# A change to a kernel

A Trainium2 kernel in Tile for eight cores. Each change is traced through the code before it is run; then its result is given, and at the end why.

## The inputs

From the reference program:

~~~python
kernel_name = 'mk_prb_d1_jaxref_r8_c0c512'
~~~

The reference program's inputs, by name, type and shape, before any split over the cores:

~~~text
L0_attn_hidden_states: bfloat16 [2, 512, 512]
L0_attn_qkv_w: bfloat16 [12288, 512]
L0_attn_out_w: bfloat16 [512, 4096]
L0_attn_gate_w: bfloat16 [4096, 512]
L0_attn_norm_w: bfloat16 [4096]
L0_ffn_W_base: bfloat16 [512, 512]
L0_ffn_b_base: bfloat16 [512]
L0_ffn_W_router: bfloat16 [8, 512]
L0_ffn_A: bfloat16 [8, 16, 512]
L0_ffn_B: bfloat16 [8, 512, 16]
~~~

## The kernel

This version passes the check below.

~~~python
import ml_dtypes
import numpy as np
from contextlib import ExitStack
import concourse.bass as bass
from concourse import mybir
F32 = mybir.dt.float32
BF16 = mybir.dt.bfloat16
AF = mybir.ActivationFunctionType
ALU = mybir.AluOpType
GROUPS = [list(range(8))]
ALL = ("core_a", "core_b", "hbm")
PIECES = [
    (0, (0, 1, 2, 3), 0, 512),
    (1, (0,), 0, 512),
    (1, (1,), 0, 512),
    (1, (2,), 0, 512),
    (1, (3,), 0, 256),
    (1, (3,), 256, 512),
]
ZP = [(0, (0, 1, 2, 3)), (1, (0, 1)), (1, (2, 3))]
def input_shard_spec():
    return {
        "L0_attn_qkv_w": (ALL, None),
        "L0_attn_gate_w": (ALL, None),
        "L0_attn_out_w": (None, ALL),
        "L0_attn_norm_w": (ALL,),
    }
def _slopes():
    h = np.arange(32, dtype=np.float64) + 1.0
    base = 1.0 / 2.0 ** (8.0 / 32)
    factor = 1.0 - 1 / (31 + 1e-05) + 1e-05
    return (base**h) * factor
def _decay_table():
    d = np.arange(256)[None, :] - np.arange(128)[:, None]
    e = np.exp(-_slopes()[None, :, None] * np.maximum(d, 0)[:, None, :]) * (d >= 0)[:, None, :]
    e = np.concatenate([e, e[:, :, 0:128]], axis=2)
    e = e.reshape(128, 8, 4, 384).transpose(1, 0, 2, 3)
    return np.ascontiguousarray(e).astype(ml_dtypes.bfloat16)
def _chunk_table():
    sl = _slopes().reshape(8, 1, 4, 1)
    qd = np.exp(-sl * (np.arange(256) + 1.0))
    qd = np.broadcast_to(qd, (8, 128, 4, 256)).reshape(8, 128, 1024)
    m = 128 * np.arange(2)[None, None, :, None] + np.arange(128)[None, :, None, None]
    kd = np.exp(-sl.reshape(8, 1, 1, 4) * (255.0 - m)).reshape(8, 128, 8)
    return np.concatenate([qd, kd], axis=2).astype(ml_dtypes.bfloat16)
def kernel(tc, ins, outs):
    nc = tc.nc
    x = ins["L0_attn_hidden_states"]
    qkv_w, gate_w = ins["L0_attn_qkv_w"], ins["L0_attn_gate_w"]
    out_w, norm_w = ins["L0_attn_out_w"], ins["L0_attn_norm_w"]
    W_base, b_base = ins["L0_ffn_W_base"], ins["L0_ffn_b_base"]
    W_router, A, B = ins["L0_ffn_W_router"], ins["L0_ffn_A"], ins["L0_ffn_B"]
    out = outs[0]
    decay_dram = nc.inline_tensor(_decay_table(), name="decay")
    chunk_dram = nc.inline_tensor(_chunk_table(), name="chunk")
    rp = np.arange(128) % 16
    sel_np = np.zeros((128, 2, 32), ml_dtypes.bfloat16)
    sel_np[np.arange(128), 0, rp] = 1.0
    sel_np[np.arange(128), 1, 16 + rp] = 1.0
    sel_dram = nc.inline_tensor(sel_np.reshape(128, 64), name="selmat")
    with ExitStack() as ctx:
        cst = ctx.enter_context(tc.tile_pool(name="cst", bufs=1))
        wk = ctx.enter_context(tc.tile_pool(name="wk", bufs=2))
        ps = ctx.enter_context(
            tc.tile_pool(name="ps", bufs=2, space=bass.MemoryType.PSUM)
        )
        ctx.enter_context(tc.manual_schedule())
        BUFS = {"proj": 3, "sc": 2, "at": 2, "misc": 1}
        def psum(shape, dt, tag, name):
            return ps.tile(shape, dt, name=name, tag=tag, bufs=BUFS[tag])
        xt = [cst.tile([128, 512], BF16, name=f"xt{i}") for i in range(4)]
        xt2 = [cst.tile([128, 2, 512], BF16, name=f"xu{i}") for i in range(2)]
        W = cst.tile([128, 4, 4, 384], BF16, name="W")
        gT = cst.tile([128, 4, 512], BF16, name="gT")
        owT = cst.tile([128, 4, 512], BF16, name="owT")
        wbT = cst.tile([128, 4, 512], BF16, name="wbT")
        AT = cst.tile([128, 4, 128], BF16, name="AT")
        T = cst.tile([128, 4, 384], BF16, name="T")
        QK = cst.tile([128, 1032], BF16, name="QK")
        nc.sync.dma_start(out=xt[0][:], in_=x[0, 0:128, :])
        tiny = cst.tile([128, 1], F32, name="tiny")
        warm = cst.tile([128, 512], BF16, name="warm")
        nc.vector.memset(tiny[:], 0.0)
        nc.vector.memset(warm[:], 1.0)
        for j in range(1, 4):
            nc.scalar.dma_start(out=xt[j][:], in_=x[0, 128 * j : 128 * j + 128, :])
        nc.scalar.activation(tiny[:], tiny[:], AF.Silu)
        for h in range(4):
            n = 256 if h < 2 else 384
            nc.sync.dma_start_transpose(W[:, :, h, 0:n], qkv_w[384 * h : 384 * h + n, :])
        for i in range(2):
            nc.sync.dma_start(
                out=xt2[i][:],
                in_=x[1, 256 * i : 256 * i + 256, :].rearrange("(t p) c -> p t c", p=128),
            )
        pid = nc.sync.partition_id()
        nc.sync.dma_start(
            out=T[:], in_=decay_dram[bass.ds(pid, 1)].rearrange("o p h c -> (o p) h c")
        )
        for h in range(2):
            r = 384 * h + 256
            nc.sync.dma_start_transpose(W[:, :, h, 256:384], qkv_w[r : r + 128, :])
        nc.sync.dma_start(
            out=QK[:], in_=chunk_dram[bass.ds(pid, 1)].rearrange("o p c -> (o p) c")
        )
        nc.sync.dma_start_transpose(gT[:], gate_w[:, :])
        xo = cst.tile([128, 512], BF16, name="xo")
        sel = cst.tile([128, 2, 32], BF16, name="sel")
        nw = cst.tile([128, 4], BF16, name="nw")
        bb = cst.tile([128, 512], BF16, name="bb")
        wr = cst.tile([8, 512], BF16, name="wr")
        bn = cst.tile([128, 4, 8, 16], BF16, name="bn")
        BT = cst.tile([128, 4, 128], BF16, name="BT")
        with nc.allow_non_contiguous_dma(reason="small"):
            nc.sync.dma_start(out=nw[:], in_=norm_w[:].rearrange("(h p) -> p h", p=128))
        def own_loads():
            for b in range(2):
                nc.sync.dma_start(
                    out=xo[64 * b : 64 * b + 64, :],
                    in_=x[b].rearrange("(j s p) c -> s j p c", j=4, s=8)[
                        bass.ds(pid, 1)
                    ].rearrange("s j p c -> (s j) p c"),
                )
        def bn_loads():
            with nc.allow_non_contiguous_dma(reason="small"):
                for ob in range(4):
                    nc.gpsimd.dma_start(
                        out=bn[:, ob],
                        in_=B[:, 128 * ob : 128 * ob + 128, :].rearrange("e p r -> p e r"),
                    )
        def late_loads():
            nc.sync.dma_start(out=wr[:], in_=W_router[:, :])
            nc.sync.dma_start(
                out=sel[:], in_=sel_dram[:, :].rearrange("p (a m) -> p a m", a=2)
            )
            with nc.allow_non_contiguous_dma(reason="small"):
                nc.sync.dma_start(
                    out=bb[:],
                    in_=b_base[:].rearrange("(o c) -> o c", o=1).broadcast_to([128, 512]),
                )
            nc.sync.dma_start_transpose(AT[:], A[:, :, :].rearrange("e r d -> (e r) d"))
            nc.sync.dma_start_transpose(wbT[:], W_base[:, :])
            nc.sync.dma_start_transpose(BT[:], bn[:].rearrange("p o e r -> p (o e r)"))
        ident = cst.tile([128, 128], BF16, name="ident")
        nc.gpsimd.affine_select(
            out=ident[:], in_=warm[:, 0:128], pattern=[[-1, 128]],
            compare_op=ALU.is_equal, fill=0.0, base=0, channel_multiplier=1,
        )
        mhalf = cst.tile([128, 1], F32, name="mhalf")
        nc.vector.memset(mhalf[:], -0.5)
        pwm = psum([128, 512], F32, "misc", "pwarm")
        NW = 8
        for i in range(NW):
            nc.tensor.matmul(
                pwm[:], warm[:, 0:128], warm[:], start=(i == 0), stop=(i == NW - 1)
            )
        xnT = [cst.tile([128, 4, 512], BF16, name=f"xnT{b}") for b in range(2)]
        xoT = cst.tile([128, 4, 128], BF16, name="xoT")
        def ln_stats(t):
            st = wk.tile([128, 6], F32, name="st", bufs=9)
            mv = wk.tile([128, 2], F32, name="mv", bufs=9)
            rs = wk.tile([128, 1], F32, name="rs", bufs=9)
            ve = wk.tile([128, 1], F32, name="ve", bufs=9)
            nc.vector.bn_stats(st[:], t)
            nc.vector.bn_aggr(mv[:], st[:])
            nc.gpsimd.tensor_scalar(ve[:], mv[:, 1:2], 1e-5, None, op0=ALU.add)
            nc.gpsimd.tensor_tensor(rs[:], ve[:], mhalf[:], op=ALU.pow)
            return mv, rs
        def ln_norm(t, mr):
            mv, rs = mr
            xn = wk.tile([128, 512], BF16, name="xn", bufs=9)
            nc.vector.tensor_scalar(
                xn[:], t, mv[:, 0:1], rs[:], op0=ALU.subtract, op1=ALU.mult
            )
            return xn
        def transp(xn, dest):
            pt = psum([128, 4, 128], BF16, "at", "pt")
            for k in range(4):
                nc.tensor.transpose(pt[:, k], xn[:, 128 * k : 128 * k + 128], ident[:])
            nc.scalar.copy(dest, pt[:])
        q, v, s_ = {}, {}, {}
        tg = [cst.tile([128, 4, 512], F32, name=f"tg{b}") for b in range(2)]
        def proj_T(b, lhs, dest, func, scale):
            p = psum([128, 512], F32, "proj", "pp")
            for k in range(4):
                nc.tensor.matmul(
                    p[:], lhs(k), xnT[b][:, k], start=(k == 0), stop=(k == 3)
                )
            nc.scalar.activation(dest, p[:], func, scale=scale)
        def proj_v(b, j):
            p = psum([128, 4, 128], F32, "proj", "pv")
            for k in range(4):
                nc.tensor.matmul(
                    p[:], xnT[b][:, k, 128 * j : 128 * j + 128],
                    W[:, k, :, 256:384],
                    start=(k == 0), stop=(k == 3),
                )
            r = cst.tile([128, 4, 128], BF16, name=f"v{b}{j}")
            nc.scalar.activation(r[:], p[:], AF.Silu)
            v[b, j] = r
        KT = {
            (b, i): cst.tile([128, 2, 2, 256], BF16, name=f"K{b}{i}")
            for b in range(2) for i in range(2)
        }
        def kk(b, h, t):
            return KT[b, h // 2][:, t // 256, h % 2, t % 256 : t % 256 + 128]
        def silu_qk(b, h, o, p):
            if o == 0:
                q[b, h] = cst.tile([128, 512], BF16, name=f"q{b}{h}")
                nc.scalar.activation(q[b, h][:], p[:], AF.Silu)
            else:
                nc.scalar.activation(
                    KT[b, h // 2][:, :, h % 2], p[:].rearrange("p (a c) -> p a c", a=2), AF.Silu
                )
        def proj_qk(b, h, o):
            p = psum([128, 512], F32, "proj", "pp")
            for k in range(4):
                nc.tensor.matmul(
                    p[:], W[:, k, h, o : o + 128], xnT[b][:, k], start=(k == 0), stop=(k == 3)
                )
            silu_qk(b, h, o, p)
        def proj_q(b, h):
            proj_qk(b, h, 0)
            q_dec(b, h)
        def proj_k(b, h):
            proj_qk(b, h, 128)
        def proj_g(b, h):
            proj_T(
                b, lambda k: gT[:, k, 128 * h : 128 * h + 128], tg[b][:, h], AF.Tanh, 0.5
            )
        def score(b, h, *chunks):
            for c in chunks:
                p = psum([128, 384], F32, "sc", "psc")
                t = 256 * c
                nc.tensor.matmul(
                    p[:, 0:256], kk(b, h, t), q[b, h][:, t : t + 256],
                    start=True, stop=True,
                )
                nc.tensor.matmul(
                    p[:, 256:384], kk(b, h, t + 128),
                    q[b, h][:, t + 128 : t + 256], start=True, stop=True,
                )
                s = wk.tile([128, 384], BF16, name=f"s{c}", tag=f"s{c}", bufs=8)
                nc.vector.tensor_tensor(s[:], p[:], T[:, h], op=ALU.mult)
                s_[b, c, h] = s
        kt, vd, qd, KV = {}, {}, {}, {}
        def k_tok(b, i):
            kt[b, i] = cst.tile([128, 4, 128], BF16, name=f"kt{b}{i}")
            nc.sync.dma_start_transpose(
                kt[b, i][:], KT[b, i][:, 0].rearrange("p h c -> p (h c)")
            )
        def q_dec(b, h):
            qd[b, h] = cst.tile([128, 256], BF16, name=f"qd{b}{h}")
            nc.gpsimd.tensor_tensor(
                qd[b, h][:], q[b, h][:, 256:512], QK[:, 256 * h : 256 * h + 256], op=ALU.mult
            )
        def v_dec(b, j):
            vd[b, j] = cst.tile([128, 4, 128], BF16, name=f"vd{b}{j}")
            nc.gpsimd.tensor_tensor(
                vd[b, j][:], v[b, j][:],
                QK[:, 1024 + 4 * j : 1028 + 4 * j]
                .rearrange("p (h o) -> p h o", o=1)
                .broadcast_to([128, 4, 128]),
                op=ALU.mult,
            )
        def state(b):
            p = psum([128, 4, 128], F32, "proj", "pkv")
            for h in range(4):
                for j in range(2):
                    nc.tensor.matmul(
                        p[:, h], kt[b, h // 2][:, 2 * (h % 2) + j], vd[b, j][:, h], start=(j == 0), stop=(j == 1)
                    )
            KV[b] = cst.tile([128, 4, 128], BF16, name=f"KV{b}")
            nc.scalar.copy(KV[b][:], p[:])
        y, sq, pa_ = {}, {}, {}
        def av(b, i, tag="at", hs=(0, 1, 2, 3)):
            n = len(hs)
            pa = psum([128, n, 128], F32, tag, "pa")
            for h in hs:
                c = i // 2
                ops = [(v[b, 2 * c][:, h], s_[b, c, h][:, 128 * (i % 2) : 128 * (i % 2) + 128])]
                if i % 2:
                    ops.append((v[b, i][:, h], s_[b, c, h][:, 256:384]))
                if c:
                    r = 128 * (i % 2)
                    ops.append((KV[b][:, h], qd[b, h][:, r : r + 128]))
                for m, (lt, rh) in enumerate(ops):
                    nc.tensor.matmul(
                        pa[:, h - hs[0]], lt, rh, start=(m == 0), stop=(m == len(ops) - 1)
                    )
            if hs[0] == 0:
                y[b, i] = wk.tile([128, 4, 128], BF16, name="y", bufs=4)
                sq[b, i] = wk.tile([128, 4, 128], BF16, name="sq", bufs=4)
            hr = slice(hs[0], hs[0] + n)
            nc.vector.scalar_tensor_tensor(
                y[b, i][:, hr], tg[b][:, hr, 128 * i : 128 * i + 128], 1.0, pa[:],
                op0=ALU.add, op1=ALU.mult,
            )
            pa_[b, i, hs[0]] = pa, hr
        pq_ = {}
        def square(b, i, h0=0):
            pa, hr = pa_[b, i, h0]
            nc.scalar.activation(sq[b, i][:, hr], pa[:], AF.Square)
        def ssq(b, i):
            if i == 0:
                pq_[b] = psum([128, 4], F32, "misc", "pq")
            for h in range(4):
                nc.tensor.matmul(
                    pq_[b][:, i : i + 1], sq[b, i][:, h], warm[:, 0:1],
                    start=(h == 0), stop=(h == 3),
                )
        ow2 = cst.tile([128, 4, 512], BF16, name="ow2")
        nwf = cst.tile([128, 4], F32, name="nwf")
        def prep_ow():
            nc.vector.tensor_scalar(nwf[:], nw[:], 32.0, None, op0=ALU.mult)
            for h in range(4):
                nc.vector.tensor_scalar(
                    ow2[:, h], owT[:, h], nwf[:, h : h + 1], None, op0=ALU.mult
                )
        NE = range(len(PIECES))
        SH = [[128, len(js), hi - lo] for _, js, lo, hi in PIECES]
        po = [cst.tile(SH[e], BF16, name=f"po{e}") for e in NE]
        rc = [cst.tile(SH[e], BF16, name=f"rc{e}") if e else None for e in NE]
        rd = cst.tile([64, 512], BF16, name="rd")
        ev = [cst.tile(SH[e], BF16, name=f"ev{e}") for e in NE]
        zs = [cst.tile([128, len(js)], F32, name=f"zs{z}") for z, (_, js) in enumerate(ZP)]
        zrows = [slice(64 * b + 16 * js[0], 64 * b + 16 * js[-1] + 16) for b, js in ZP]
        zrt = [cst.tile([128, 8], F32, name=f"zr{z}") for z in range(len(ZP))]
        zr = [zrt[z][zrows[z], :] for z in range(len(ZP))]
        def outproj(b, j, c0=0, c1=512, tag="proj", eng="act"):
            for e, (pb, js, lo, hi) in enumerate(PIECES):
                if pb == b and j in js and lo <= c0 and c1 <= hi:
                    break
            p = psum([128, c1 - c0], F32, tag, "po")
            for h in range(4):
                nc.tensor.matmul(
                    p[:], y[b, j][:, h], ow2[:, h, c0:c1], start=(h == 0), stop=(h == 3)
                )
            dst = po[e][:, js.index(j), c0 - lo : c1 - lo]
            if eng == "act":
                nc.scalar.copy(dst, p[:])
            else:
                nc.vector.tensor_copy(dst, p[:])
        base = cst.tile([128, 512], F32, name="base")
        F = {}
        def ffn_a():
            wrT = wk.tile([128, 4, 8], BF16, name="wrT")
            p = psum([128, 4, 8], BF16, "proj", "pwr")
            for k in range(4):
                nc.tensor.transpose(p[:, k], wr[:, 128 * k : 128 * k + 128], ident[:8, :8])
            nc.vector.tensor_copy(wrT[:], p[:])
            F["wrT"] = wrT
        def ffn_b():
            ph = psum([128, 136], F32, "proj", "phl")
            for k in range(4):
                nc.tensor.matmul(
                    ph[:, 128:136], xoT[:, k], F["wrT"][:, k], start=(k == 0), stop=(k == 3)
                )
            for k in range(4):
                nc.tensor.matmul(ph[:, 0:128], xoT[:, k], AT[:, k], start=(k == 0), stop=(k == 3))
            lg = wk.tile([128, 8], F32, name="lg")
            hh = wk.tile([128, 128], F32, name="hh")
            nc.vector.tensor_copy(lg[:], ph[:, 128:136])
            nc.vector.tensor_copy(hh[:], ph[:, 0:128])
            mx = wk.tile([128, 8], F32, name="mx")
            ix = wk.tile([128, 8], mybir.dt.uint32, name="ix")
            nc.vector.max(out=mx[:], in_=lg[:])
            nc.vector.max_index(out=ix[:], in_max=mx[:], in_values=lg[:])
            ixf = wk.tile([128, 2], F32, name="ixf")
            nc.vector.tensor_copy(ixf[:], ix[:, 0:2])
            df = wk.tile([128, 1], F32, name="df")
            nc.vector.tensor_tensor(df[:], mx[:, 0:1], mx[:, 1:2], op=ALU.subtract)
            th = wk.tile([128, 1], F32, name="th")
            nc.scalar.activation(th[:], df[:], AF.Tanh, scale=0.5)
            io8 = wk.tile([128, 8], F32, name="io8")
            nc.gpsimd.iota(
                io8[:], pattern=[[1, 8]], base=0, channel_multiplier=0,
                allow_small_or_imprecise_dtypes=True,
            )
            xb = wk.tile([128, 512], F32, name="xb")
            nc.gpsimd.tensor_tensor(xb[:], xo[:], bb[:], op=ALU.add)
            F.update(th=th, io8=io8, xb=xb, hh=hh, ixf=ixf)
        def ffn_c():
            w12 = wk.tile([128, 2], F32, name="w12")
            nc.vector.tensor_scalar(w12[:, 0:1], F["th"][:], 1.0, None, op0=ALU.add)
            nc.vector.tensor_scalar(
                w12[:, 1:2], F["th"][:], -1.0, 1.0, op0=ALU.mult, op1=ALU.add
            )
            cb = wk.tile([128, 2, 8], F32, name="cb")
            for i in range(2):
                nc.vector.tensor_scalar(
                    cb[:, i], F["io8"][:], F["ixf"][:, i : i + 1], w12[:, i : i + 1],
                    op0=ALU.is_equal, op1=ALU.mult,
                )
            cmb = wk.tile([128, 8], F32, name="cmb")
            nc.vector.tensor_tensor(cmb[:], cb[:, 0], cb[:, 1], op=ALU.add)
            hw = wk.tile([128, 8, 16], BF16, name="hw")
            nc.vector.tensor_tensor(
                hw[:], F["hh"][:].rearrange("p (e r) -> p e r", e=8),
                cmb[:].rearrange("p (e o) -> p e o", o=1).broadcast_to([128, 8, 16]),
                op=ALU.mult,
            )
            F["hw"] = hw
        def ffn_d():
            pw = psum([128, 128], BF16, "proj", "pw")
            nc.tensor.transpose(pw[:], F["hw"][:].rearrange("p e r -> p (e r)"), ident[:])
            hwT = wk.tile([128, 128], BF16, name="hwT")
            nc.vector.tensor_copy(hwT[:], pw[:])
            pf = psum([128, 512], F32, "proj", "pf")
            for k in range(4):
                nc.tensor.matmul(pf[:], xoT[:, k], wbT[:, k], start=(k == 0), stop=False)
            nc.tensor.matmul(pf[:], hwT[:], BT[:].rearrange("p o c -> p (o c)"), start=False, stop=True)
            nc.vector.tensor_tensor(base[:], pf[:], F["xb"][:], op=ALU.add)
        rr = [cst.tile([128, 1], F32, name=f"rr{b}") for b in range(2)]
        def z_send(z):
            b, js = ZP[z]
            nc.vector.tensor_scalar(
                zs[z][:], pq_[b][:, js[0] : js[-1] + 1], 4096 * 1e-5 / 8, None, op0=ALU.add
            )
            s = SEMS.pop(0)
            inc = cc.remote_dma_broadcast_einops(
                zr[z], zs[z][:], remote_sem=s,
                rearrange="R (S p) j -> S (j p) R", sizes={"p": 16},
            )
            cc.wait_inc(s, inc, acquire=[zr[z]])
        def z_finish(z):
            b, js = ZP[z]
            o = zrows[z]
            ms = wk.tile([128, 1], F32, name="ms")
            nc.vector.tensor_reduce(
                ms[o, :], zr[z], axis=mybir.AxisListType.X, op=ALU.add
            )
            nc.gpsimd.tensor_tensor(rr[b][o, :], ms[o, :], mhalf[o, :], op=ALU.pow)
        def a2a(e):
            s = SEMS.pop(0)
            inc = cc.remote_dma_broadcast_einops(
                rc[e][:], po[e][:], remote_sem=s,
                rearrange="R (S p) j c -> S (R p) j c", sizes={"p": 16},
            )
            cc.wait_inc(s, inc, acquire=[rc[e][:]])
        res = [cst.tile([128, SH[e][2]], BF16, name=f"res{e}") for e in NE]
        def reduce(e, tag="sc"):
            b, js, c0, c1 = PIECES[e]
            lo, hi = 64 * b + 32 * (js[0] // 2), 64 * b + 32 * (js[-1] // 2) + 32
            pr = psum([128, c1 - c0], F32, tag, "pr")
            for g in range(2):
                o = slice(64 * b + 32 * g, 64 * b + 32 * g + 32)
                use = [j for j in js if j // 2 == g]
                for n, j in enumerate(use):
                    nc.tensor.matmul(
                        pr[o, :], sel[:, j % 2], rc[e][:, js.index(j)],
                        start=(n == 0), stop=(n == len(use) - 1),
                    )
            o = slice(lo, hi)
            nc.vector.scalar_tensor_tensor(
                res[e][o, :], pr[o, :], rr[b][o, 0:1], base[o, c0:c1],
                op0=ALU.mult, op1=ALU.add,
            )
        def scatter0():
            s = SEMS.pop(0)
            inc = cc.remote_dma_broadcast_einops(
                rd[:], po[0][:], remote_sem=s, op=ALU.add,
                reduce="R (S p) j c -> S (j p) c", sizes={"p": 16},
            )
            cc.wait_inc(s, inc, acquire=[rd[:]], acquire_for_writing=[po[0][:]])
        def reduce0():
            nc.vector.scalar_tensor_tensor(
                res[0][0:64, :], rd[:], rr[0][0:64, 0:1], base[0:64, :],
                op0=ALU.mult, op1=ALU.add,
            )
        def gather(e, eng=None):
            b, js, c0, c1 = PIECES[e]
            r0 = 64 * b + 16 * js[0]
            s = SEMS.pop(0)
            inc = cc.remote_dma_broadcast_einops(
                ev[e][:], res[e][r0 : r0 + 16 * len(js), :], remote_sem=s,
                repeat="R (j p) c -> S (R p) j c", sizes={"p": 16},
            )
            cc.wait_inc(s, inc, acquire=[ev[e][:]])
            if eng is not False:
                store(e, eng)
        def store(e, eng=None):
            b, js, c0, c1 = PIECES[e]
            (eng or nc.sync).dma_start(
                out=out[b, 128 * js[0] : 128 * js[-1] + 128, c0:c1].rearrange(
                    "(j q) c -> q j c", q=128
                ),
                in_=ev[e][:],
            )
        pqk = {}
        pqk[0, 0] = psum([128, 512], F32, "proj", "pp")
        pqk[0, 128] = psum([128, 512], F32, "proj", "pp")
        pqk[1, 0] = psum([128, 512], F32, "proj", "pp")
        pqk[1, 128] = psum([128, 512], F32, "sc", "pp2")
        def qk_tile(j):
            c = slice(128 * j, 128 * j + 128)
            for (h, o), p in pqk.items():
                for k in range(4):
                    nc.tensor.matmul(
                        p[:, c], W[:, k, h, o : o + 128], xnT[0][:, k, c],
                        start=(k == 0), stop=(k == 3),
                    )
        mr = {}
        mr[0] = ln_stats(xt[0][:])
        mr[1] = ln_stats(xt[1][:])
        transp(ln_norm(xt[0][:], mr[0]), xnT[0][:, :, 0:128])
        mr[2] = ln_stats(xt[2][:])
        transp(ln_norm(xt[1][:], mr[1]), xnT[0][:, :, 128:256])
        qk_tile(0)
        mr[3] = ln_stats(xt[3][:])
        transp(ln_norm(xt[2][:], mr[2]), xnT[0][:, :, 256:384])
        qk_tile(1)
        transp(ln_norm(xt[3][:], mr[3]), xnT[0][:, :, 384:512])
        qk_tile(2)
        qk_tile(3)
        for (h, o), p in pqk.items():
            silu_qk(0, h, o, p)
        XB = [xt2[0][:, 0], xt2[0][:, 1], xt2[1][:, 0], xt2[1][:, 1]]
        m = [ln_stats(t) for t in XB]
        for i in range(4):
            nc.sync.dma_start_transpose(
                xnT[1][:, :, 128 * i : 128 * i + 128], ln_norm(XB[i], m[i])[:]
            )
        nc.sync.dma_start_transpose(owT[:], out_w[:, :])
        bn_loads()
        q_dec(0, 0)
        q_dec(0, 1)
        proj_q(0, 2)
        proj_k(0, 2)
        score(0, 0, 0, 1)
        proj_q(0, 3)
        score(0, 1, 0)
        proj_k(0, 3)
        k_tok(0, 0)
        k_tok(0, 1)
        own_loads()
        late_loads()
        score(0, 1, 1)
        proj_v(0, 0)
        v_dec(0, 0)
        score(0, 2, 0)
        proj_v(0, 1)
        v_dec(0, 1)
        score(0, 2, 1)
        proj_v(0, 2)
        score(0, 3, 0)
        proj_v(0, 3)
        score(0, 3, 1)
        for h in range(4):
            proj_g(0, h)
        prep_ow()
        mo = ln_stats(xo[:])
        proj_k(1, 0)
        av(0, 0)
        av(0, 1)
        state(0)
        nc.sync.dma_start_transpose(xoT[:], ln_norm(xo[:], mo)[:])
        proj_k(1, 1)
        k_tok(1, 0)
        square(0, 0)
        square(0, 1)
        outproj(0, 0)
        proj_k(1, 2)
        ssq(0, 0)
        av(0, 2)
        outproj(0, 1)
        square(0, 2)
        av(0, 3)
        ssq(0, 1)
        proj_k(1, 3)
        k_tok(1, 1)
        square(0, 3)
        ssq(0, 2)
        outproj(0, 2)
        proj_q(1, 0)
        ssq(0, 3)
        outproj(0, 3)
        proj_q(1, 1)
        score(1, 0, 0)
        seen = cst.tile([1, 8], BF16, name="seen")
        for i, t in enumerate((wbT, BT, xoT, AT, owT, xnT[1], kt[0, 1], kt[1, 1])):
            nc.gpsimd.tensor_copy(seen[:, i : i + 1], t[0:1, 0, 0:1])
        with tc.collective(
            replica_groups=GROUPS, shared_outs=[rd[:], zr[0]], shared_ins=[po[0][:]], sems=2
        ) as cc:
            SEMS = list(cc.sems)
            z_send(0)
            scatter0()
            proj_q(1, 2)
            score(1, 0, 1)
            score(1, 1, 0)
            ffn_a()
            proj_q(1, 3)
            score(1, 1, 1)
            ffn_b()
            score(1, 2, 0)
            proj_v(1, 0)
            v_dec(1, 0)
            score(1, 2, 1)
            z_finish(0)
            ffn_c()
            proj_v(1, 1)
            v_dec(1, 1)
            score(1, 3, 0)
            proj_g(1, 0)
            score(1, 3, 1)
            ffn_d()
            proj_g(1, 1)
            state(1)
        with tc.collective(
            replica_groups=GROUPS,
            shared_outs=[t[:] for t in rc[1:] + ev] + zr[1:],
            sems=len(ZP) + 2 * len(PIECES) - 2,
        ) as cc:
            SEMS = list(cc.sems)
            reduce0()
            gather(0)
            proj_g(1, 2)
            proj_g(1, 3)
            av(1, 0)
            av(1, 1)
            square(1, 0)
            square(1, 1)
            proj_v(1, 2)
            outproj(1, 0)
            ssq(1, 0)
            ssq(1, 1)
            z_send(1)
            a2a(1)
            proj_v(1, 3)
            z_finish(1)
            outproj(1, 1)
            a2a(2)
            reduce(1)
            gather(1)
            av(1, 2)
            square(1, 2)
            av(1, 3, "sc", (0, 1))
            square(1, 3, 0)
            av(1, 3, "sc", (2, 3))
            square(1, 3, 2)
            reduce(2, "at")
            gather(2, False)
            outproj(1, 2, 0, 256)
            outproj(1, 2, 256, 512)
            ssq(1, 2)
            ssq(1, 3)
            z_send(2)
            a2a(3)
            outproj(1, 3, 0, 256)
            a2a(4)
            outproj(1, 3, 256, 512)
            a2a(5)
            store(2, nc.scalar)
            z_finish(2)
            for e in (3, 4, 5):
                reduce(e)
                gather(e, nc.scalar if e == 3 else nc.sync)
~~~

## The check

Each version is built for the chip and then run in the instruction-level simulator with its race detector on. The run must end, and the outputs must be finite and agree with the reference within bounds. A version can fail by a data race, a semaphore race, a deadlock, NaN or inf, wrong values, a read of memory that it has not written, or a refusal by the build. The simulator fills memory that was never written with NaN and refuses most reads of bytes that still belong to an earlier tile. Tile gives a tile its slot at its first write; tiles of one tag take their slots in the order in which the code first writes them, while other ready work may be reordered; a deadlock over slots is found when the kernel is built.

## Change 1, to the kernel above

~~~diff
--- before.py
+++ after.py
@@ -301,13 +301,22 @@
         def square(b, i, h0=0):
             pa, hr = pa_[b, i, h0]
             nc.scalar.activation(sq[b, i][:, hr], pa[:], AF.Square)
+        sa = {}
+        def sumh(b, i):
+            hf = wk.tile([128, 2, 128], BF16, name="hf", bufs=4)
+            nc.vector.tensor_tensor(hf[:], sq[b, i][:, 0:2], sq[b, i][:, 2:4], op=ALU.add)
+            sa[b, i] = hf
         def ssq(b, i):
             if i == 0:
                 pq_[b] = psum([128, 4], F32, "misc", "pq")
-            for h in range(4):
-                nc.tensor.matmul(
-                    pq_[b][:, i : i + 1], sq[b, i][:, h], warm[:, 0:1],
-                    start=(h == 0), stop=(h == 3),
+            src = sa.get((b, i))
+            n = 4 if src is None else 2
+            if src is None:
+                src = sq[b, i]
+            for h in range(n):
+                nc.tensor.matmul(
+                    pq_[b][:, i : i + 1], src[:, h], warm[:, 0:1],
+                    start=(h == 0), stop=(h == n - 1),
                 )
         ow2 = cst.tile([128, 4, 512], BF16, name="ow2")
         nwf = cst.tile([128, 4], F32, name="nwf")
@@ -320,8 +329,10 @@
         NE = range(len(PIECES))
         SH = [[128, len(js), hi - lo] for _, js, lo, hi in PIECES]
         po = [cst.tile(SH[e], BF16, name=f"po{e}") for e in NE]
-        rc = [cst.tile(SH[e], BF16, name=f"rc{e}") if e else None for e in NE]
-        rd = cst.tile([64, 512], BF16, name="rd")
+        rc = [cst.tile(SH[e], BF16, name=f"rc{e}") if e > 2 else None for e in NE]
+        RD = [slice(0, 64), slice(64, 80), slice(80, 96)]
+        rd = [cst.tile([128, 512], BF16, name=f"rd{e}") for e in range(3)]
+        nc.gpsimd.memset(rd[2][64:96, :], 0.0)
         ev = [cst.tile(SH[e], BF16, name=f"ev{e}") for e in NE]
         zs = [cst.tile([128, len(js)], F32, name=f"zs{z}") for z, (_, js) in enumerate(ZP)]
         zrows = [slice(64 * b + 16 * js[0], 64 * b + 16 * js[-1] + 16) for b, js in ZP]
@@ -456,16 +467,18 @@
                 res[e][o, :], pr[o, :], rr[b][o, 0:1], base[o, c0:c1],
                 op0=ALU.mult, op1=ALU.add,
             )
-        def scatter0():
+        def scatter(e):
             s = SEMS.pop(0)
             inc = cc.remote_dma_broadcast_einops(
-                rd[:], po[0][:], remote_sem=s, op=ALU.add,
+                rd[e][RD[e], :], po[e][:], remote_sem=s, op=ALU.add,
                 reduce="R (S p) j c -> S (j p) c", sizes={"p": 16},
             )
-            cc.wait_inc(s, inc, acquire=[rd[:]], acquire_for_writing=[po[0][:]])
-        def reduce0():
+            cc.wait_inc(s, inc, acquire=[rd[e][RD[e], :]], acquire_for_writing=[po[e][:]])
+        def finish_rows(e):
+            b = PIECES[e][0]
+            o = (slice(0, 64), slice(64, 80), slice(64, 96))[e]
             nc.vector.scalar_tensor_tensor(
-                res[0][0:64, :], rd[:], rr[0][0:64, 0:1], base[0:64, :],
+                res[e][o, :], rd[e][o, :], rr[b][o, 0:1], base[o, :],
                 op0=ALU.mult, op1=ALU.add,
             )
         def gather(e, eng=None):
@@ -517,20 +530,24 @@
             silu_qk(0, h, o, p)
         XB = [xt2[0][:, 0], xt2[0][:, 1], xt2[1][:, 0], xt2[1][:, 1]]
         m = [ln_stats(t) for t in XB]
-        for i in range(4):
+        def b1_norm(i):
             nc.sync.dma_start_transpose(
                 xnT[1][:, :, 128 * i : 128 * i + 128], ln_norm(XB[i], m[i])[:]
             )
-        nc.sync.dma_start_transpose(owT[:], out_w[:, :])
+        b1_norm(0)
+        b1_norm(1)
         bn_loads()
         q_dec(0, 0)
         q_dec(0, 1)
         proj_q(0, 2)
         proj_k(0, 2)
         score(0, 0, 0, 1)
+        b1_norm(2)
+        b1_norm(3)
+        nc.sync.dma_start_transpose(owT[:], out_w[:, :])
         proj_q(0, 3)
+        proj_k(0, 3)
         score(0, 1, 0)
-        proj_k(0, 3)
         k_tok(0, 0)
         k_tok(0, 1)
         own_loads()
@@ -561,18 +578,22 @@
         square(0, 1)
         outproj(0, 0)
         proj_k(1, 2)
+        sumh(0, 0)
         ssq(0, 0)
         av(0, 2)
         outproj(0, 1)
         square(0, 2)
         av(0, 3)
+        sumh(0, 1)
         ssq(0, 1)
         proj_k(1, 3)
         k_tok(1, 1)
         square(0, 3)
+        sumh(0, 2)
         ssq(0, 2)
         outproj(0, 2)
         proj_q(1, 0)
+        sumh(0, 3)
         ssq(0, 3)
         outproj(0, 3)
         proj_q(1, 1)
@@ -581,11 +602,11 @@
         for i, t in enumerate((wbT, BT, xoT, AT, owT, xnT[1], kt[0, 1], kt[1, 1])):
             nc.gpsimd.tensor_copy(seen[:, i : i + 1], t[0:1, 0, 0:1])
         with tc.collective(
-            replica_groups=GROUPS, shared_outs=[rd[:], zr[0]], shared_ins=[po[0][:]], sems=2
+            replica_groups=GROUPS, shared_outs=[rd[0][RD[0], :], zr[0]], shared_ins=[po[0][:]], sems=2
         ) as cc:
             SEMS = list(cc.sems)
             z_send(0)
-            scatter0()
+            scatter(0)
             proj_q(1, 2)
             score(1, 0, 1)
             score(1, 1, 0)
@@ -609,11 +630,12 @@
             state(1)
         with tc.collective(
             replica_groups=GROUPS,
-            shared_outs=[t[:] for t in rc[1:] + ev] + zr[1:],
+            shared_outs=[t[:] for t in rc[3:] + ev] + zr[1:] + [rd[e][RD[e], :] for e in (1, 2)],
+            shared_ins=[po[1][:], po[2][:]],
             sems=len(ZP) + 2 * len(PIECES) - 2,
         ) as cc:
             SEMS = list(cc.sems)
-            reduce0()
+            finish_rows(0)
             gather(0)
             proj_g(1, 2)
             proj_g(1, 3)
@@ -623,15 +645,17 @@
             square(1, 1)
             proj_v(1, 2)
             outproj(1, 0)
+            sumh(1, 0)
             ssq(1, 0)
+            sumh(1, 1)
             ssq(1, 1)
             z_send(1)
-            a2a(1)
+            scatter(1)
             proj_v(1, 3)
             z_finish(1)
             outproj(1, 1)
-            a2a(2)
-            reduce(1)
+            scatter(2)
+            finish_rows(1)
             gather(1)
             av(1, 2)
             square(1, 2)
@@ -639,7 +663,7 @@
             square(1, 3, 0)
             av(1, 3, "sc", (2, 3))
             square(1, 3, 2)
-            reduce(2, "at")
+            finish_rows(2)
             gather(2, False)
             outproj(1, 2, 0, 256)
             outproj(1, 2, 256, 512)
@@ -650,9 +674,9 @@
             outproj(1, 3, 0, 256)
             a2a(4)
             outproj(1, 3, 256, 512)
+            z_finish(2)
             a2a(5)
             store(2, nc.scalar)
-            z_finish(2)
             for e in (3, 4, 5):
                 reduce(e)
                 gather(e, nc.scalar if e == 3 else nc.sync)
~~~

### Trace

1. The diff, in order.
- `sumh`/`sa`: new wk tile `hf` [128,2,128] BF16, bufs=4, a VectorE add of two halves of `sq`. `ssq` uses two matmuls where `sa` has an entry.
- `rc` keeps only e=3,4,5. `rd` becomes three [128,512] tiles, row slices `RD` 0:64, 64:80, 80:96, with a gpsimd memset of `rd[2][64:96]`.
- `scatter0`/`reduce0` become `scatter(e)`/`finish_rows(e)`.
- `b1_norm` splits the batch-1 norms; `owT` load and `proj_k(0,3)` move.
- `sumh` calls are inserted.
- The first collective's shared list names `rd[0][RD[0]]`.
- The second collective drops `rc[1]`, `rc[2]`, adds `rd[1]`, `rd[2]` slices and `shared_ins=[po[1][:], po[2][:]]`.
- `a2a(1)`, `a2a(2)`, `reduce(1)`, `reduce(2,"at")` become scatter and finish_rows; `z_finish(2)` moves before `a2a(5)`.

2. `sumh`. Who writes `sq` before the add? `square(0,0)` precedes `sumh(0,0)`, `square(0,1)` precedes `sumh(0,1)`, `square(0,3)` precedes `sumh(0,3)`; `square(1,0)` and `square(1,1)` precede theirs. Each writes all four heads. Batch 1, i=2 and 3, have no `sa` entry, so n=4, and `square(1,3,0)` plus `square(1,3,2)` cover the heads. For n=2, start is at h=0 and stop at h=1. `hf` has six users on four slots: (1,0) needs (0,0)'s slot, whose last reader `ssq(0,0)` is far earlier. Both add inputs start at partition 0, SBUF, one quadrant. The added rounding is one bf16 rounding of positive terms. Legal and ordered.

3. Moved batch-1 norms. Could a ring of nine slots be exceeded? `st`, `mv`, `rs`, `ve` each have 4+4+1 = 9 uses; `xn` also 9. All fit without reuse. `xnT[1]` is first read in `proj_k(1,0)`, after all four `b1_norm` calls. `owT` is read in `prep_ow`, after its load. `b1_norm(2)` waits on VectorE behind `score(0,0,0,1)`, which needs T, W and batch-0 data; those DMAs sit earlier on sync. No wait points back to a later sync transfer. `proj_k(0,3)` before `score(0,1,0)` takes a proj slot freed by an earlier ACT Silu, and `k_tok(0,1)` still follows it.

4. Rows. e=1: (j p) = 16 rows, `RD[1]` = 64:80, `finish_rows(1)` reads 64:80, and `gather(1)` uses r0 = 64, rows 64:80. e=2: scatter fills 80:96; `finish_rows(2)` reads 64:96, whose rows 64:80 come from the memset. `gather(2)` has r0 = 80, rows 80:96. `rr[1]` rows 64:96 come from `z_finish(1)`, since zrows[1] = 64:96. `base` is full from `ffn_d`. Starts are 64 for engine operands; only DMA starts at 80. `res[2][64:80]` holds an unused result. The memset overlaps 80:96 but is issued before the collective that shares those rows, so the shared-out hand-over follows it. e=0: rows 0:64 throughout.

5. Semaphore count. Second collective: 3 + 12 - 2 = 13. Pops: gathers 0 to 5 = 6; z_send 1 and 2 = 2; scatter 1 and 2 = 2; a2a 3, 4, 5 = 3. Total 13, each taken once. `z_finish(2)` before `a2a(5)`: it waits on `z_send(2)` from every core, and no core's `z_send(2)` depends on an `a2a(5)`. No cycle. Remaining `reduce(e)` for 3, 4, 5 uses g=1 and `rc[3..5]`, still allocated.

6. Space. `rd` was 1 KiB per partition and becomes 3 KiB; `rc[1]`, `rc[2]` drop 2 KiB; `hf` adds 2 KiB. Growth of 2 KiB is small. The removed `reduce(2,"at")` only frees a PSUM use.

7. What does a scatter read, and when is that data written? In the first collective the call is `reduce="R (S p) j c -> S (j p) c"` with `op=ALU.add`, into an `rd` that nothing zeroed. A push by eight cores into that destination would add onto unwritten bytes, and the Trainium skill, DMA page, says an accumulate reads its destination and writes later, with additions lost when two meet. So the passing form must combine peers' `po[0]` values as sources: peers read this core's `po[0]`. The names agree: `shared_ins=[po[0][:]]`, and afterwards `acquire_for_writing=[po[0][:]]`, which takes it back from remote readers.

8. Which line tells a peer that `po[0]` is written? In the passing code, `outproj(0,0)` to `outproj(0,3)` all stand before `with tc.collective(... shared_ins=[po[0][:]] ...)`. The hand-over at collective entry therefore follows every write. Nothing between entry and `scatter(0)` writes `po[0]`.

9. The same test on `po[1]`. The second `with tc.collective(` lists `shared_ins=[po[1][:], po[2][:]]` at entry. The writer of `po[1]` is `outproj(1,0)`, through `nc.scalar.copy(dst, p[:])`, placed inside the block after `gather(0)`, `av(1,0)` and `proj_v(1,2)`. `po[2]` is written by `outproj(1,1)`, later still, after `scatter(1)`. At entry neither tile has ever been written. A fast core reaching `scatter(1)` has its own `po[1]` ready, by its local dependency, but needs seven peers' `po[1]` rows.

10. Does some other signal order peers' writes before that read? `z_send(1)` precedes `scatter(1)`, but its `cc.wait_inc(s, inc, acquire=[zr[z]])` acquires only `zr[1]`, and its sources depend on `ssq`, not on the ACT copy into `po[1]`. `gather(0)`'s wait acquires `ev[0]`. The scatter's own semaphore reports completion, after the reads. The earlier a2a form needed none of this: it pushed a locally written `po[1]` into a remote `rc[1]`, whose readiness really existed at entry. Whether the collective sends a second source-ready signal per call is not shown; no printed line shows one.

11. Weighing. Tiles, rows, slots, counts and space close. The open fault is that `po[1]` and `po[2]` are handed to peers at entry and written afterwards, with no `acquire_for_writing` before the write. A peer's read through the scatter and the owner's ScalarE copy are unordered. Unwritten NaN could also be read, or the builder could object to the write, but the unordered pair is the expected first report. Since the hidden readiness mechanism is unprinted, a pass stays possible. The forecast is a data race on `po[1]`.

Verdict before the run: it fails with a data race (chance of passing: 33 in 100).

### Result

The version failed with a data race.

~~~text
concourse.bass_interp.WorkerRaceCondition: Worker process crashed during simulation: 1 (exit code 1), 2 (exit code 1), 3 (exit code 1), 4 (exit code 1), 5 (exit code 1), 6 (exit code 1), 7 (exit code 1), 8 (exit code 1)
Worker 1 raised bass_rust.RaceCondition: Multi-core race on po1_173: prior op issued by core 0, current op issued by core 6 (detected on core 0)
READ(po1_173) without proper synchronization with prior op WRITE(po1_173) which is core 0 Activation instruction #53, but this READ is only synchronized with core 0 Activation instructions through #44.
Prior Instruction I-927 : ACT TensorCopy wait:S[PE_88]>=334 out=[dt.bfloat16@po1_173_set:[[512, 128], [1, 512]]] in=[dt.float32@po_922_set:[[512, 128], [1, 512]]]  update:S[Activation_88]++1 layer=timed_kernel
Current Instruction I-940 :  PL RemoteDMABroadcastHostgenTriggerAnt wait:S[Activation_88]>=50 out=[dt.bfloat16@rd1_182_set+32768:[[512, 16], [1, 512]]] in=[dt.bfloat16@po1_173_set:[[512, 128], [1, 512]]] contiguous_bytes=1024 remote_sem=105 remote_sem_name=collective_4_88 local_sem_update=SyncUpdate(sync_type='semaphore', id=136, ant_name='DMAHOSTGEN2_88', update_mode='sem-add-imm', update_value=16, update_reg=None) src_stride_d=4194304 src_stride_i=262144 src_stride_j=0 dst_stride_s=0 dst_stride_i=262144 dst_stride_j=0 dim_i=16 dim_j=1 dst_shared=False cce=1 cce_dtype=6 replica_group_size=8 p [cut]
Prior Instruction Traceback:
File "kernel.py", line 647, in kernel
outproj(1, 0)
File "kernel.py", line 352, in outproj
nc.scalar.copy(dst, p[:])
Current Instruction Traceback:
File "kernel.py", line 653, in kernel
scatter(1)
File "kernel.py", line 472, in scatter
inc = cc.remote_d
~~~

## Trying a fix

Step 9 found this fault. Core 0's `ACT TensorCopy` #53, from `outproj(1, 0)`, writes `po1_173`; core 6's `scatter(1)` reads it ordered only through core 0's #44. `po[2]` has the same slip. Both writers must precede the entry that lists them in `shared_ins`.

~~~diff
--- before.py
+++ after.py
@@ -629,4 +629,14 @@
             proj_g(1, 1)
             state(1)
+        proj_g(1, 2)
+        proj_g(1, 3)
+        av(1, 0)
+        av(1, 1)
+        square(1, 0)
+        square(1, 1)
+        proj_v(1, 2)
+        outproj(1, 0)
+        proj_v(1, 3)
+        outproj(1, 1)
         with tc.collective(
             replica_groups=GROUPS,
@@ -638,12 +648,4 @@
             finish_rows(0)
             gather(0)
-            proj_g(1, 2)
-            proj_g(1, 3)
-            av(1, 0)
-            av(1, 1)
-            square(1, 0)
-            square(1, 1)
-            proj_v(1, 2)
-            outproj(1, 0)
             sumh(1, 0)
             ssq(1, 0)
@@ -652,7 +654,5 @@
             z_send(1)
             scatter(1)
-            proj_v(1, 3)
             z_finish(1)
-            outproj(1, 1)
             scatter(2)
             finish_rows(1)
~~~

Every write of `po[1]` and `po[2]` now stands before the entry that shares them, as with `po[0]` in the first collective. The moved calls keep their order within each PSUM tag and need only local data. The semaphore count stays 13 and no tile is added. The scatters into rows 64:80 and 80:96, never completed before, could hide a second fault; a pass is likely. Chance of passing: 84 in 100.

The patched version passed the check.

The run confirms that writing `po[1]` and `po[2]` before the entry removes the race with both scatters kept; it was not run on a chip. The patch cures the fault but adds more order than needed: `gather(0)` and `scatter(1)` now stand behind `outproj(1, 1)`, giving up the overlap of `gather(0)` with the moved calls. A separate collective for `gather(0)`, opened before those calls, might keep that overlap; no run tested it, or either half of the move alone.

## Why change 1 failed

A broadcast with `reduce=` is a pull: each receiver reads its slice from the sources of all 8 cores, so a wait on the receiver's own copy orders nothing on its peers. The printed order over the peers' sources is the hand-over at entry, and `outproj(1, 0)` and `outproj(1, 1)` stood after it. This rule for `reduce=` comes from the tools' source. Before the change, `a2a(1)` and `a2a(2)` pushed a locally ordered `po` into an `rc` handed over at entry.

On a chip this would be harmful too (not run): nothing printed bounds the skew between cores from the entry to `scatter(1)`, so a core running ahead can pull stale or unwritten `po[1]`.

The trace in hindsight. The forecast was right. Steps 7 to 10 decided it, and their conclusions hold. One side remark is false: step 3 says that the DMAs for T, W and the batch-0 data sit earlier on sync, but `xt[1]` to `xt[3]` are loaded by `nc.scalar.dma_start`. Its conclusion stands, since those loads are issued early and wait on no later sync transfer.

Recounted: 6 + 2 + 2 + 3 = 13 semaphores, nine `ln_stats` uses on nine slots, six `hf` tiles on four, and 2 KiB of net growth all hold.

Step 7 inferred the pull from the arguments, and the message confirms it by showing one core reading another core's source. Step 10 left open a source-ready signal; the message shows that no such signal covered the write of `po[1]`.

The second fault named, `po[2]` through `scatter(2)`, has the same form and was not reached by the first run. The patched version keeps both scatters and passes with both writers ahead of the entry, so the row slices, the memset of `rd[2]` and the rest of the change hold in the check as well.

To carry over. When a push between cores is changed into a `reduce=` broadcast, check that every peer's source is fully written before the collective entry that lists it in `shared_ins`, or before some other signal from its owner that each reader waits for, because the local wait before the call orders only this core's own copy.
